# A change to a kernel

A Trainium2 kernel in raw Bass. Each change is traced through the code before it is run; then its result is given, and at the end why.

## The inputs

From the reference program:

~~~python
kernel_name = 'mk_macaron_d1_jaxref_r4_64ac9c'
~~~

The reference program's inputs, by name, type and shape:

~~~text
L0_attn_x: float32 [8, 512, 512]
L0_attn_Wq: float32 [512, 512]
L0_attn_Wk: float32 [512, 512]
L0_attn_Wv: float32 [512, 512]
L0_attn_Wo: float32 [512, 512]
L0_ffn_w_gate_up: float32 [4096, 512]
L0_ffn_w_proj: float32 [512, 2048]
~~~

## The kernel

This version passes the check below. Parts that the changes do not touch are left out, as marked.

~~~python
from contextlib import ExitStack
import math
import concourse.bass as bass
from concourse import mybir
F32 = mybir.dt.float32
F16 = mybir.dt.float16
BF16 = mybir.dt.bfloat16
U32 = mybir.dt.uint32
ALU = mybir.AluOpType
ACT = mybir.ActivationFunctionType
AX = mybir.AxisListType
RMAX = bass.bass_isa.ReduceOp.max
P = 128
HEADS = 32
LN_EPS = 1e-5
RMS_EPS = 2.0 ** -23
CLIP_MIN = 1.0011717677116394e-08
NEG = -2.0 ** 100
PROB_LOG2 = 15
def macaron(nc, x, Wq, Wk, Wv, Wo, w_gate_up, w_proj, out):
    B, S, D = x.shape
    H = w_proj.shape[1]
    KD, KH = D // P, H // P
    DK = D // HEADS
    NB = B * S // P
    BPS = S // P
    CH = 512
    NC = H // CH
# ... lines 29 to 32 left out
    RING = 8
    QRING = 3
    VW = 2 * DK + 1
    VS = VW + 1
# ... lines 37 to 42 left out
    NGU, NWP = 2 * H // 512, D // P
    NTU = NGU + NWP
    G64 = 32
    UNITS = [u for c in range(NC) for u in (c, NC + c)] + list(range(NGU, NTU))
    LN_A, XHAT_A, SPLIT_A = -5, -4, -2
    UP_A, SQ_A, ADD_A = 0, 4, 5
    LN_B, XHAT_B, SPLIT_B = 5, 6, 7
    Q_AT, K_AT, V_AT = 8, 9, 11
    SCORES = 12
    PROB = SCORES + 1
    PV = SCORES + 2
    NORM = PV + 1
    SPLIT_O, WO_AT = NORM + 7, 23
    LN_C, XHAT_C, SPLIT_C = 24, 25, 26
    UP_C, SQ_C, ADD_C = 28, 32, 33
    STEPS = 8 * (NB - 1) + ADD_C + 1
    with ExitStack() as ctx:
        def sb(name, shape, dt):
            return ctx.enter_context(nc.sbuf_tensor(name, shape, dt))
        def psum(name, shape):
            return ctx.enter_context(nc.psum_tensor(name, shape, F32))
        def sem(name):
            return ctx.enter_context(nc.semaphore(name))
# ... lines 66 to 69 left out
        ps_o = psum("ps_o", [P, CH])
# ... lines 71 to 75 left out
        Q, K, V, O = range(4)
# ... lines 77 to 79 left out
        xt = {s: sb(f"xt_{s}", [P, 2, KD, P], F16) for s in "ABC"}
# ... lines 81 to 93 left out
        o_norm = sb("o_norm", [P, D], F32)
        oh = sb("oh", [P, 2, D], F16)
        ot = sb("ot", [P, 2, KD, P], F16)
# ... lines 97 to 102 left out
        prob_bias = sb("prob_bias", [P, 1], F32)
        row_max = sb("row_max", [P, HEADS], F32)
        exp_bias = sb("exp_bias", [P, HEADS], F32)
# ... lines 106 to 120 left out
        neg_exp_scale = sb("neg_exp_scale", [P, 1], F32)
# ... lines 122 to 170 left out
        a_hi = sem("a_hi")
        a_lo = sem("a_lo")
# ... lines 173 to 175 left out
        p_q, p_k, p_v = sem("p_q"), sem("p_k"), sem("p_v")
        p_s = sem("p_s")
        p_pv = sem("p_pv")
        p_wo = sem("p_wo")
        a_xh = {s: sem(f"a_xh_{s}") for s in "ABC"}
        a_tanh = {s: sem(f"a_tanh_{s}") for s in "AC"}
        a_hh = {s: sem(f"a_hh_{s}") for s in "AC"}
        a_sq = {s: sem(f"a_sq_{s}") for s in "AC"}
        a_q, a_k, a_v = sem("a_q"), sem("a_k"), sem("a_v")
        a_exp = sem("a_exp")
        g_bias = sem("g_bias")
        a_ph = sem("a_ph")
        a_oh = sem("a_oh")
        g_xl = {s: sem(f"g_xl_{s}") for s in "ABC"}
        d_gate = {s: sem(f"d_gate_{s}") for s in "AC"}
        d_h = {s: sem(f"d_h_{s}") for s in "AC"}
        d_sqm = {s: sem(f"d_sqm_{s}") for s in "AC"}
        d_q, d_k, d_v = sem("d_q"), sem("d_k"), sem("d_v")
        d_mx = sem("d_mx")
        d_pl = sem("d_pl")
        g_ol = sem("g_ol")
        d_osum, d_rinv = sem("d_osum"), sem("d_rinv")
        d_on = sem("d_on")
        d_x1, d_x2, d_x3 = sem("d_x1"), sem("d_x2"), sem("d_x3")
        d_st = {s: sem(f"d_st_{s}") for s in "ABC"}
        d_mv = {s: sem(f"d_mv_{s}") for s in "ABC"}
        d_ve = {s: sem(f"d_ve_{s}") for s in "ABC"}
        g_xh = {s: sem(f"g_xh_{s}") for s in "ABC"}
        g_rstd = {s: sem(f"g_rstd_{s}") for s in "ABC"}
        g_rms = {s: sem(f"g_rms_{s}") for s in "AC"}
        d_hl = {s: sem(f"d_hl_{s}") for s in "AC"}
        g_acc = {s: sem(f"g_acc_{s}") for s in "AC"}
        g_fold = {s: sem(f"g_fold_{s}") for s in "AC"}
        g_fill = sem("g_fill")
        x_in = [sem(f"x_in{n}") for n in (0, 1)]
        x_out = sem("x_out")
        t_x = {s: sem(f"t_x_{s}") for s in "ABC"}
        t_q, t_k, t_o = sem("t_q"), sem("t_k"), sem("t_o")
        t_ph = [sem(f"t_ph{n}") for n in (0, 1)]
        t_pl = [sem(f"t_pl{n}") for n in (0, 1)]
        NCONST = 8
        def need(eng, s, n):
            if n > 0:
                eng.wait_ge(s, n)
        def block_at(step, offset):
            b, rest = divmod(step - offset, 8)
            return b if rest == 0 and 0 <= b < NB else None
        def group_at(step, offset):
            n = step - offset
            return (n // 8, n % 8) if 0 <= n < 8 * NB else (None, None)
        def groups_by(step, offset):
            return min(max(step - offset + 1, 0), 8 * NB)
        def ffn_at(step):
            b, c = divmod(step - UP_A, 8)
            if c < 4 and 0 <= b < NB:
                return "A", b, c
            b, c = divmod(step - UP_C, 8)
            if c < 4 and 0 <= b < NB:
                return "C", b, c
            return None, None, None
        def ffn_before(step):
            for t in range(step - 1, UP_A - 1, -1):
                if ffn_at(t)[0]:
                    return ffn_at(t)
            return None, None, None
        def added_before(step):
            for t in range(step - 2, UP_A - 1, -2):
                if ffn_at(t)[0] and ffn_at(t)[2] > 0:
                    return ffn_at(t)
            return None, None, None
        SPLITS = (("A", SPLIT_A), ("B", SPLIT_B), ("C", SPLIT_C))
        def split_free(eng, step, s):
            for t in range(step - 1, step - 9, -1):
                for of_s, offset in SPLITS:
                    b = block_at(t, offset)
                    if b is not None:
                        eng.wait_ge(t_x[of_s], 16 * (b + 1))
                        return
            eng.wait_ge(t_x["A"], 16)
        def xhat_free(eng, step):
            for t in range(step, step - 9, -1):
                for of_s, offset in SPLITS:
                    b = block_at(t, offset)
                    if b is not None:
                        eng.wait_ge(g_xl[of_s], b + 1)
                        return
            eng.wait_ge(g_xl["A"], 1)
        def slot(b):
            return stream[:, b % RING, :]
        def early_chunk(n, behind):
            c = (n - 2 - behind) // 2
            return c if (n - 2 - behind) % 2 == 0 and 0 <= c < NC else None
        def weight_half(step, behind):
            n = step - 2 - behind
            return n if 0 <= n < 8 else None
        def flat(ap):
            return ap.rearrange("p a b -> p (a b)")
        def head_view(ap):
            return ap.rearrange("p (h d) -> p h d", d=DK)
        def first_half(b):
            return 0 if b % BPS else 1
        def prob_part(ap, b):
            return ap[:, first_half(b):2, :, :]
        def prob_f32(b, g):
            return masked[:, g % 2, :, :].rearrange("p h (t k) -> p t h k", t=2)[:, first_half(b):2, :, :]
        block = ctx.enter_context(nc.Block())
        @block.sync
        def _(sp):
            def load_x(b):
                rows = slice(b * P, (b + 1) * P)
                sp.dma_start(slot(b), xf[rows, :]).then_inc(x_in[b % 2], 16)
            def transpose(dst, src, done):
                sp.dma_start_transpose(dst, src).then_inc(done, 16)
            def normalised_t(s, b, consumed, n):
                sp.wait_ge(g_xl[s], b + 1)
                need(sp, consumed, n)
                transpose(xt[s][:, :, :, :].rearrange("p a b c -> p (a b) c"), flat(xh[:, :, :]), t_x[s])
# ... lines 293 to 312 left out
            for step in range(STEPS + 1):
# ... lines 314 to 320 left out
                if b is not None:
# ... lines 322 to 326 left out
                    transpose(kt[:, :, b % BPS, :], k4[:, :, :, :].rearrange("p a b c -> p (a b c)"), t_k)
                b, g = group_at(step, PROB)
                if b is not None:
                    need(sp, p_pv, 8 * b + g - 1)
                    sp.wait_ge(a_ph, 8 * b + g + 1)
                    first = first_half(b)
                    transpose(pt[:, g % 2, 0, first:2, :, :].rearrange("p a b c -> p (a b) c"),
                              prob[:, g % 2, 0, first:2, :, :].rearrange("p a b c -> p (a b c)"), t_ph[g % 2])
                    sp.wait_ge(d_pl, 8 * b + g + 1)
                    transpose(pt[:, g % 2, 1, first:2, :, :].rearrange("p a b c -> p (a b) c"),
                              prob[:, g % 2, 1, first:2, :, :].rearrange("p a b c -> p (a b c)"), t_pl[g % 2])
                b = block_at(step, SPLIT_B)
                if b is not None:
                    normalised_t("B", b, p_v, b)
                b = block_at(step, SPLIT_C)
                if b is not None:
                    normalised_t("C", b, p_up["C"], 8 * b)
                b = block_at(step, SPLIT_A)
                if b is not None and b > 0:
                    normalised_t("A", b, p_up["A"], 8 * b)
                b = block_at(step, SPLIT_O)
                if b is not None:
                    sp.wait_ge(g_ol, b + 1)
                    need(sp, p_wo, b)
                    transpose(ot[:, :, :, :].rearrange("p a b c -> p (a b) c"), flat(oh[:, :, :]), t_o)
                b = block_at(step, ADD_C + 1)
                if b is not None:
                    sp.wait_ge(d_x3, b + 1)
                    sp.dma_start(of[b * P:(b + 1) * P, :], slot(b)).then_inc(x_out, 16)
                b = block_at(step, LN_A - 8)
                if b is not None and b >= 4:
                    if b < RING:
                        sp.wait_ge(a_tr, 2)
# ... lines 360 to 362 left out
                    load_x(b)
            sp.wait_ge(x_out, 16 * NB)
        @block.gpsimd
        def _(pool):
# ... lines 367 to 369 left out
            pool.memset(neg_half[:, :], -0.5).then_inc(consts, 1)
            pool.memset(prob_bias[:, :], PROB_LOG2 * math.log(2.0)).then_inc(consts, 1)
            pool.wait_ge(consts, 5)
            pool.affine_select(out=id32[:, :], in_=id32[:, :], compare_op=ALU.not_equal, fill=1.0, base=0,
# ... lines 374 to 379 left out
            def power(dst, src, ready, done, b):
                pool.wait_ge(ready, b + 1)
                pool.tensor_tensor(out=dst[:, :], in0=src[:, :], in1=neg_half[:, :], op=ALU.pow).then_inc(done, 1)
            def norm_apply(s, b):
                pool.wait_ge(g_rstd[s], b + 1)
                pool.tensor_scalar(xhat[:, :], slot(b), mean_var[s][:, 0:1], rstd[s][:, 0:1],
                                  ALU.subtract, ALU.mult).then_inc(g_xh[s], 1)
            def low(dst, src, hi, ready, n, done):
                pool.wait_ge(ready, n)
                pool.tensor_tensor(out=dst, in0=src, in1=hi, op=ALU.subtract).then_inc(done, 1)
            power(rstd["A"], var_eps["A"], d_ve["A"], g_rstd["A"], 0)
            norm_apply("A", 0)
            low(xh[:, 1, :], xhat[:, :], xh[:, 0, :], a_xh["A"], 1, g_xl["A"])
            pool.wait_ge(w_gmax, NGU + 1)
            pool.partition_all_reduce(gu_max[:, :], gu_absmax[:, :], P, RMAX).then_inc(w_gall, 1)
            def step_of(step):
                if step == 0:
                    for n in (0, 1):
                        pool.wait_ge(w_q[n], NTU // 2)
                    pool.memset(q4[:, :, :, 3, :], 0.0).then_inc(g_fill, 1)
                    pool.memset(k4[:, :, 3, :], 0.0).then_inc(g_fill, 1)
                if step == 2:
                    pool.wait_ge(a_mx, 4)
                    pool.partition_all_reduce(w_max[:, :], w_absmax[:, :], P, RMAX).then_inc(a_all, 1)
                if step == 6:
                    pool.wait_ge(d_h["A"], 2 * NC)
                    pool.memset(v[:, :, :, 2 * DK:VS], 1.0).then_inc(g_fill, 1)
                b = block_at(step, ADD_A)
                if b is not None:
                    power(rms_inv["A"], sq_mean["A"], d_sqm["A"], g_rms["A"], b)
                b = block_at(step, ADD_C)
                if b is not None:
                    power(rms_inv["C"], sq_mean["C"], d_sqm["C"], g_rms["C"], b)
                for s, offset in SPLITS:
                    b = block_at(step, offset)
                    if b is not None and (s != "A" or b > 0):
                        low(xh[:, 1, :], xhat[:, :], xh[:, 0, :], a_xh[s], b + 1, g_xl[s])
                b, g = group_at(step, SCORES)
                if b is not None:
                    pool.wait_ge(d_mx, 16 * b + 2 * g + 2)
                    need(pool, a_exp, 8 * (b - 1) + g + 1)
                    pool.tensor_scalar(exp_bias[:, 4 * g:4 * g + 4], row_max[:, 4 * g:4 * g + 4], neg_exp_scale[:, 0:1],
                                       prob_bias[:, 0:1], ALU.mult, ALU.add).then_inc(g_bias, 1)
                s, bf, c = ffn_at(step - 1)
                if s and c > 0:
                    pool.wait_ge(a_sq[s], 4 * bf + c + 1)
                    need(pool, g_acc[s], 3 * bf + c - 1)
                    pool.tensor_tensor(out=acc[s][:, :], in0=acc[s][:, :], in1=sq[:, (step - 1) % 2, :],
                                       op=ALU.add).then_inc(g_acc[s], 1)
                if s and c == 3:
                    pool.wait_ge(g_acc[s], 3 * bf + 3)
                    pool.tensor_tensor(out=acc[s][:, 0:256], in0=acc[s][:, 0:256], in1=acc[s][:, 256:512],
                                       op=ALU.add).then_inc(g_fold[s], 1)
                    pool.wait_ge(g_fold[s], 2 * bf + 1)
                    pool.tensor_tensor(out=acc[s][:, 0:P], in0=acc[s][:, 0:P], in1=acc[s][:, P:2 * P],
                                       op=ALU.add).then_inc(g_fold[s], 1)
                for s, offset in (("B", XHAT_B), ("C", XHAT_C), ("A", XHAT_A)):
                    b = block_at(step, offset)
                    if b is not None and (s != "A" or b > 0):
                        power(rstd[s], var_eps[s], d_ve[s], g_rstd[s], b)
                        xhat_free(pool, step)
                        norm_apply(s, b)
                b = block_at(step, SPLIT_O)
                if b is not None:
                    low(oh[:, 1, :], o_norm[:, :], oh[:, 0, :], a_oh, b + 1, g_ol)
            for step in range(STEPS):
                step_of(step)
        @block.scalar
        def _(act):
            def copy(dst, src, ready, n, done, scale=1.0):
                act.wait_ge(ready, n)
                act.activation(dst, src, ACT.Copy, scale=scale).then_inc(done, 1)
            def tanh_half(s, b, c, step):
                act.wait_ge(p_up[s], 8 * b + 2 * c + 1)
                act.activation(hid[:, step % 2, :], ps_g[:, :], ACT.Tanh,
                               scale=0.5 * 2.0 ** -XS_LOG2).then_inc(a_tanh[s], 1)
            def magnitudes(n):
                act.wait_ge(w_in[n % 2], 16 * (n // 2 + 1))
                need(act, w_q[(n - 3) % 2], (n - 3) // 2 + 1)
                act.activation(w_abs[n % 3], w_raw[n % 2], ACT.Abs).then_inc(w_mag, 1)
            def signs(n):
                act.activation(w_sign[n % 3], w_raw[n % 2], ACT.Sign).then_inc(w_parts, 1)
            def spread(n):
                act.wait_ge(w_grp, n + 1)
                need(act, w_dif, n)
                act.activation(w_wide.rearrange("p (g k) -> p g k", g=G64),
                               grp_scale[:, n % 2, :].unsqueeze(2).to_broadcast([P, G64, 64]),
                               ACT.Copy).then_inc(w_spread, 1)
            def store(n):
                u = UNITS[n]
                act.wait_ge(w_tr, n + 1)
                dst = (wgu_t[:, :, u * 512:(u + 1) * 512] if u < NGU else
                       wp_t[:, :, (u - NGU) * P:(u - NGU + 1) * P])
                k = dst.shape[1] // 2
                for half in (0, 1):
                    t = act.activation(dst[:, k * half:k * half + k, :],
                                       ps_w[n % 2][half].bitcast(BF16).rearrange("p (a b) -> p a b", a=k), ACT.Copy)
                t.then_inc(w_st, 1)
            def attention_weight(n):
                m, k = n // 2, slice(n % 2 * 2, n % 2 * 2 + 2)
                act.wait_ge(a_tr, n + 1)
                act.wait_ge(sc_step, 7)
                act.activation(wat_hi[m][:, k, :], ps_s[:, 0:2 * CH].rearrange("p (k d) -> p k d", k=2), ACT.Copy,
                               scale=w_scale[:, m:m + 1]).then_inc(a_hi, 1)
            copy(xh[:, 0, :], xhat[:, :], g_xh["A"], 1, a_xh["A"])
            magnitudes(0)
            for n in range(NTU + 2):
# ... lines 487 to 497 left out
            def step_of(step):
# ... lines 499 to 501 left out
                if b is not None:
                    need(act, t_q, 16 * (b - 1))
                    if b == 0:
                        act.wait_ge(g_fill, 2)
                    copy(q4[:, b % 2, :, 0:3:2, :],
                         head_view(ps_m[:, :]).unsqueeze(2).to_broadcast([P, HEADS, 2, DK]), p_q, b + 1, a_q,
                         2.0 ** -QK_LOG2)
                b = block_at(step, K_AT + 1)
                if b is not None:
                    need(act, t_k, 16 * b)
                    copy(k4[:, :, 0:2, :], head_view(ps_m[:, :]).unsqueeze(2).to_broadcast([P, HEADS, 2, DK]),
                         p_k, b + 1, a_k, 2.0 ** -QK_LOG2)
                b = block_at(step, V_AT + 1)
                if b is not None:
                    need(act, p_pv, 8 * (b - 2))
                    if b == 0:
                        act.wait_ge(g_fill, 3)
                    copy(v[:, b % BPS, :, 0:DK], head_view(ps_m[:, :]), p_v, b + 1, a_v, 2.0 ** -V_LOG2)
                for s, offset in SPLITS:
                    b = block_at(step, offset)
                    if b is not None and (s != "A" or b > 0):
                        split_free(act, step, s)
                        copy(xh[:, 0, :], xhat[:, :], g_xh[s], b + 1, a_xh[s])
                s, b, c = ffn_at(step)
                if s and not (s == "A" and b == 0):
                    tanh_half(s, b, c, step)
                b, g = group_at(step, SCORES)
                if b is not None:
                    act.wait_ge(g_bias, 8 * b + g + 1)
                    for h in range(4):
                        p = masked[:, g % 2, h, P * first_half(b):2 * P]
                        t = act.activation(p, p, ACT.Exp, bias=exp_bias[:, 4 * g + h:4 * g + h + 1],
                                           scale=exp_scale[:, 0:1])
                    t.then_inc(a_exp, 1)
                b = block_at(step, SPLIT_O)
                if b is not None:
                    need(act, t_o, 16 * b)
                    copy(oh[:, 0, :], o_norm[:, :], d_on, 4 * b + 4, a_oh)
                s, bf, c = ffn_at(step)
                if s:
                    sb_, bb, cb = ffn_before(step - 2)
                    if sb_:
                        need(act, p_dn[sb_], 4 * bb + cb + 1)
                    copy(h_hi[:, step % 3, :], hid[:, step % 2, :], d_h[s],
                         4 * bf + c + 1 + (NC if s == "A" else 0), a_hh[s])
                    if c == 0:
                        need(act, p_sq[s], bf)
                    sa, ba, ca = added_before(step)
                    if c > 0 and sa:
                        act.wait_ge(g_acc[sa], 3 * ba + ca)
                    squares = acc[s][:, :] if c == 0 else sq[:, step % 2, :]
                    act.activation(squares, hid[:, step % 2, :], ACT.Square).then_inc(a_sq[s], 1)
                b, g = group_at(step, SCORES)
                if b is not None:
                    act.wait_ge(a_exp, 8 * b + g + 1)
                    need(act, t_ph[g % 2], 16 * (4 * b + g // 2))
                    act.activation(prob_part(prob[:, g % 2, 0, :, :, :], b), prob_f32(b, g), ACT.Copy).then_inc(a_ph, 1)
            for step in range(STEPS):
                step_of(step)
        @block.vector
        def _(dve):
            dve.wait_ge(consts, NCONST)
            dve.tensor_copy(idb[:, :], id32[:, :]).then_inc(ids, 1)
            def scales(n):
                dve.wait_ge(w_mag, n + 1)
                dve.tensor_reduce(grp_sum[:, n % 2, :], w_abs[n % 3].rearrange("p (g k) -> p g k", g=G64), AX.X,
                                  ALU.add).then_inc(w_sum, 1)
                dve.wait_ge(w_sum, n + 1)
                need(dve, w_spread, n - 1)
                dve.tensor_scalar(grp_scale[:, n % 2, :], grp_sum[:, n % 2, :], 1.0 / 64, CLIP_MIN,
                                  ALU.mult, ALU.max).then_inc(w_grp, 1)
                if UNITS[n] < NGU:
                    dve.wait_ge(w_grp, n + 1)
# ... lines 575 to 579 left out
            def quantise(n):
# ... lines 581 to 586 left out
                dve.wait_ge(w_kp, n + 1)
                dve.tensor_tensor(out=diff, in0=w, in1=diff, op=ALU.add).then_inc(w_step, 1)
                dve.wait_ge(w_step, 2 * n + 1)
                dve.tensor_tensor(out=diff, in0=diff, in1=w_keep, op=ALU.mult).then_inc(w_step, 1)
                dve.wait_ge(w_step, 2 * n + 2)
                dve.wait_ge(w_parts, n + 1)
                need(dve, w_tr, n - 1)
                dve.tensor_tensor(out=w_tern[n % 2], in0=diff, in1=w_sign[n % 3], op=ALU.mult).then_inc(w_q[n % 2], 1)
            def hidden_scale():
                dve.wait_ge(w_gall, 1)
# ... lines 597 to 599 left out
                dve.tensor_scalar(gu_prod[:, :], gu_pow2[:, 0:1], gu_pow2[:, 1:2], 2.0 ** 6, ALU.mult,
                                  ALU.mult).then_inc(fs_step, 1)
                dve.wait_ge(fs_step, 2)
                dve.reciprocal(h_scale[:, :], gu_prod[:, :]).then_inc(fs_step, 1)
                dve.wait_ge(fs_step, 3)
                dve.tensor_scalar(h_scale_u[:, :], h_scale[:, :], 0.5 * 2.0 ** (-2 * XS_LOG2), None,
                                  ALU.mult).then_inc(fs_step, 1)
                dve.tensor_tensor(out=h_scale2[:, :], in0=h_scale[:, :], in1=h_scale[:, :],
                                  op=ALU.mult).then_inc(fs_step, 1)
                dve.wait_ge(fs_step, 5)
                dve.tensor_scalar(rms_eps[:, :], h_scale2[:, :], 4.0 * RMS_EPS, None, ALU.mult).then_inc(fs_step, 1)
                dve.wait_ge(fs_step, 6)
            def largest(m):
                dve.wait_ge(a_in[m], 16)
                dve.tensor_reduce(w_absmax[:, m:m + 1], at_raw[m], AX.XY, ALU.max,
                                  apply_absolute_value=True).then_inc(a_mx, 1)
            def attention_scales():
# ... lines 617 to 623 left out
                dve.wait_ge(sc_step, 3)
                dve.tensor_scalar(w_scale[:, :], w_rec[:, :], 2.0 ** WS_LOG2, None, ALU.mult).then_inc(sc_step, 1)
                dve.tensor_scalar(neg_exp_scale[:, :], w_pow2[:, Q:Q + 1], w_pow2[:, K:K + 1],
                                  -2.0 ** (2 * (QK_LOG2 - XS_LOG2 - WS_LOG2)) / math.sqrt(DK),
                                  ALU.mult, ALU.mult).then_inc(sc_step, 1)
                dve.tensor_scalar(exp_scale[:, :], w_pow2[:, Q:Q + 1], w_pow2[:, K:K + 1],
                                  2.0 ** (2 * (QK_LOG2 - XS_LOG2 - WS_LOG2)) / math.sqrt(DK),
                                  ALU.mult, ALU.mult).then_inc(sc_step, 1)
                dve.tensor_scalar(out_scale[:, :], w_pow2[:, V:V + 1], w_pow2[:, O:O + 1],
                                  2.0 ** (V_LOG2 - XS_LOG2 - 2 * WS_LOG2), ALU.mult, ALU.mult).then_inc(sc_step, 1)
                dve.wait_ge(sc_step, 7)
            def attention_weight(n):
                m, k = n // 2, slice(n % 2 * 2, n % 2 * 2 + 2)
                dve.wait_ge(a_hi, n + 1)
                dve.scalar_tensor_tensor(out=wat_lo[m][:, k, :], in0=ps_s[:, 0:2 * CH].rearrange("p (k d) -> p k d", k=2),
                                         scalar=w_scale[:, m:m + 1], in1=wat_hi[m][:, k, :], op0=ALU.mult,
                                         op1=ALU.subtract).then_inc(a_lo, 1)
            def norm_stats(s, b, ready, n):
                dve.wait_ge(ready, n)
                dve.bn_stats(st6[s][:, :], slot(b)).then_inc(d_st[s], 1)
                dve.wait_ge(d_st[s], b + 1)
                dve.bn_aggr(mean_var[s][:, :], st6[s][:, :]).then_inc(d_mv[s], 1)
                dve.wait_ge(d_mv[s], b + 1)
                dve.tensor_scalar(var_eps[s][:, :], mean_var[s][:, 1:2], LN_EPS, 2.0 ** (-2 * XS_LOG2), ALU.add,
                                  ALU.mult).then_inc(d_ve[s], 1)
            def take_lo(dst, src, hi, ready, n, done):
                dve.wait_ge(ready, n)
                dve.tensor_tensor(out=dst, in0=src, in1=hi, op=ALU.subtract).then_inc(done, 1)
            def take_scaled_lo(dst, src, hi, ready, n, done, scale):
                dve.wait_ge(ready, n)
                dve.scalar_tensor_tensor(out=dst, in0=src, scalar=scale, in1=hi, op0=ALU.mult,
                                         op1=ALU.subtract).then_inc(done, 1)
            def gated(s, b, c, step):
                dve.wait_ge(a_tanh[s], 4 * b + c + 1)
                dve.scalar_tensor_tensor(out=hid[:, step % 2, :], in0=hid[:, step % 2, :], scalar=1.0,
                                         in1=ps_g[:, :], op0=ALU.add, op1=ALU.mult).then_inc(d_gate[s], 1)
            def hidden(s, b, c, dst, step, scale):
                dve.wait_ge(d_gate[s], 4 * b + c + 1)
                dve.wait_ge(p_up[s], 8 * b + 2 * c + 2)
                dve.scalar_tensor_tensor(out=dst, in0=ps_u[:, :], scalar=scale, in1=hid[:, step % 2, :],
                                         op0=ALU.mult, op1=ALU.mult).then_inc(d_h[s], 1)
            def masked_max(b, g):
                need(dve, d_pl, 8 * b + g - 1)
                need(dve, g_bias, 8 * (b - 1) + g + 1)
                first = 0 if b % BPS else P
                for o in range(2):
                    dve.wait_ge(p_s, 16 * b + 2 * g + o + 1)
                    for pair in range(2):
                        hd = 4 * g + 2 * pair + o
                        m = dve.tensor_tensor_reduce(masked[:, g % 2, 2 * pair + o, first:2 * P],
                                                     ps_s[:, o * CH + pair * 2 * P + first:o * CH + (pair + 1) * 2 * P],
                                                     mask[:, first:2 * P], 1.0, NEG, ALU.add, ALU.max,
                                                     row_max[:, hd:hd + 1])
                    m.then_inc(d_mx, 1)
            def normalise_o(b, ct):
                dve.wait_ge(p_pv, 8 * b + 2 * ct + 2)
                o = ps_o[:, 0:8 * VW].rearrange("p (h t) -> p h t", h=8)
                parts = o[:, :, 0:2 * DK].rearrange("p h (t d) -> p h d t", t=2)
                dve.tensor_reduce(o_sum[:, :, :], parts, AX.X, ALU.add).then_inc(d_osum, 1)
                dve.reciprocal(row_inv[:, :].unsqueeze(2), o[:, :, 2 * DK:VW]).then_inc(d_rinv, 1)
                dve.wait_ge(d_osum, 4 * b + ct + 1)
                dve.wait_ge(d_rinv, 4 * b + ct + 1)
                need(dve, g_ol, b)
                dve.tensor_tensor(out=head_view(o_norm[:, ct * P:(ct + 1) * P]), in0=o_sum[:, :, :],
                                  in1=row_inv[:, :].unsqueeze(2).to_broadcast([P, 8, DK]),
                                  op=ALU.mult).then_inc(d_on, 1)
            def square_mean(s, b):
                dve.wait_ge(p_sq[s], b + 1)
                dve.tensor_scalar(sq_mean[s][:, :], ps_sq, 4.0 / H, rms_eps[:, 0:1], ALU.mult,
                                  ALU.add).then_inc(d_sqm[s], 1)
            def add_ffn(s, b, done):
                dve.wait_ge(p_dn[s], 4 * b + 4)
                dve.wait_ge(g_rms[s], b + 1)
                dve.scalar_tensor_tensor(out=slot(b), in0=ps_y[s][:, :], scalar=rms_inv[s][:, 0:1], in1=slot(b),
                                         op0=ALU.mult, op1=ALU.add).then_inc(done, 1)
            norm_stats("A", 0, x_in[0], 16)
            for n in range(NTU + 1):
# ... lines 701 to 710 left out
            def step_of(step):
                if step == 2:
                    attention_scales()
                if weight_half(step, 1) is not None:
                    attention_weight(weight_half(step, 1))
                b = block_at(step, SQ_C + 1)
                if b is not None:
                    square_mean("C", b)
                b = block_at(step, SQ_A + 1)
                if b is not None:
                    square_mean("A", b)
                b, g = group_at(step, SCORES)
                if b is not None:
                    masked_max(b, g)
                b = block_at(step, Q_AT + 1)
                if b is not None:
                    take_scaled_lo(q4[:, b % 2, :, 1, :], head_view(ps_m[:, :]), q4[:, b % 2, :, 0, :], a_q, b + 1,
                                   d_q, 2.0 ** -QK_LOG2)
                b = block_at(step, K_AT + 1)
                if b is not None:
                    take_scaled_lo(k4[:, :, 2, :], head_view(ps_m[:, :]), k4[:, :, 0, :], a_k, b + 1, d_k,
                                   2.0 ** -QK_LOG2)
                b = block_at(step, V_AT + 1)
                if b is not None:
                    take_scaled_lo(v[:, b % BPS, :, DK:2 * DK], head_view(ps_m[:, :]), v[:, b % BPS, :, 0:DK],
                                   a_v, b + 1, d_v, 2.0 ** -V_LOG2)
                b, g = group_at(step, PROB)
                if b is not None:
                    need(dve, t_pl[g % 2], 16 * (4 * b + g // 2))
                    take_lo(prob_part(prob[:, g % 2, 1, :, :, :], b), prob_f32(b, g),
                            prob_part(prob[:, g % 2, 0, :, :, :], b), a_ph, 8 * b + g + 1, d_pl)
                s, bf, c = ffn_at(step)
                first = s == "A" and bf == 0
                if s and not first:
                    gated(s, bf, c, step)
                b = block_at(step, WO_AT + 1)
                if b is not None:
                    dve.wait_ge(p_wo, b + 1)
                    dve.scalar_tensor_tensor(out=slot(b), in0=ps_m[:, :], scalar=out_scale[:, 0:1], in1=slot(b),
                                             op0=ALU.mult, op1=ALU.add).then_inc(d_x2, 1)
                b, g = group_at(step, NORM)
                if b is not None and g % 2:
                    normalise_o(b, g // 2)
                if s:
                    so, bo, co = ffn_before(step - 1)
                    if so:
                        need(dve, d_hl[so], 4 * bo + co + 1)
                        dve.wait_ge(a_sq[so], 4 * bo + co + 1)
                    if first:
                        dve.tensor_scalar(hid[:, step % 2, :], h_first[:, c, :], h_scale[:, 0:1], None,
                                          ALU.mult).then_inc(d_h["A"], 1)
                    else:
                        hidden(s, bf, c, hid[:, step % 2, :], step, h_scale_u[:, 0:1])
                if step in (0, 1):
                    for m in ((Q, K), (V, O))[step]:
                        largest(m)
                b = block_at(step, ADD_A)
                if b is not None:
                    add_ffn("A", b, d_x1)
                b = block_at(step, ADD_C)
                if b is not None:
                    add_ffn("C", b, d_x3)
                b = block_at(step, LN_B)
                if b is not None:
                    norm_stats("B", b, d_x1, b + 1)
                b = block_at(step, LN_C)
                if b is not None:
                    norm_stats("C", b, d_x2, b + 1)
                b = block_at(step, LN_A)
                if b is not None and b > 0:
                    norm_stats("A", b, x_in[b % 2], 16 * (b // 2 + 1))
                if s:
                    take_lo(h_lo[:, step % 3, :], hid[:, step % 2, :], h_hi[:, step % 3, :], a_hh[s], 4 * bf + c + 1,
                            d_hl[s])
            for step in range(STEPS):
                step_of(step)
        @block.tensor
        def _(pe):
            pe.wait_ge(ids, 1)
            def up(s, c, half, bank):
                for j in range(4):
                    at = half * H + (4 * c + j) * P
                    for k in range(KD):
                        for part in (0, 1):
                            t = pe.matmul(bank[:, j * P:(j + 1) * P], wgu_t[:, k, at:at + P], xt[s][:, part, k, :],
                                          start=(k == 0 and part == 0), stop=(k == KD - 1 and part == 1))
                t.then_inc(p_up[s], 1)
            def attention_weight(n):
                m = n // 2
                pe.wait_ge(a_in[m], 16)
                need(pe, a_hi, n)
                need(pe, a_lo, n)
                for k in range(2):
                    for a in range(4):
                        row = (n % 2 * 2 + k) * P
                        t = pe.transpose(ps_s[:, k * CH + a * P:k * CH + (a + 1) * P], at_raw[m][:, a, row:row + P],
                                         id32[:, :])
                t.then_inc(a_tr, 1)
            def square_sum(s):
                t = pe.matmul(ps_sq, acc[s][:, 0:P], ones[:, :], start=True, stop=True)
                t.then_inc(p_sq[s], 1)
            def project(m, tokens, done):
                for k in range(KD):
                    for n, (part, w) in enumerate(((0, wat_hi), (0, wat_lo), (1, wat_hi))):
                        t = pe.matmul(ps_m[:, :], tokens[:, part, k, :], w[m][:, k, :], start=(k == 0 and n == 0),
                                      stop=(k == KD - 1 and n == 2))
                t.then_inc(done, 1)
            def scores(b, g):
# ... lines 819 to 830 left out
            def down(s, b, c, step):
                for part, ready in ((h_hi, a_hh[s]), (h_lo, d_hl[s])):
                    pe.wait_ge(ready, 4 * b + c + 1)
                    for j in range(4):
                        t = pe.matmul(ps_y[s][:, :], part[:, (step - 1) % 3, j * P:(j + 1) * P], wp_t[:, 4 * c + j, :],
                                      start=(c == 0 and j == 0 and part is h_hi), stop=(c == 3 and j == 3 and part is h_lo))
                t.then_inc(p_dn[s], 1)
            def prob_v(b, g):
                place = b % BPS
                for pair in range(2):
                    for o in range(2):
                        hd = 4 * g + 2 * pair + o
                        at = hd % 8 * VW
                        products = [(half, part) for half in ((0, 1) if place else (1,)) for part in (0, 1)]
                        for n, (half, part) in enumerate(products):
                            t = pe.matmul(ps_o[:, at:at + VW], pt[:, g % 2, part, half, 2 * pair + o, :],
                                          v[:, place - 1 + half, hd, 0:VW], start=(n == 0), stop=(n == len(products) - 1))
                t.then_inc(p_pv, 1)
# ... lines 849 to 868 left out
            def step_of(step):
                b, g = group_at(step, SCORES)
                if b is not None:
                    if step == SCORES:
                        pe.wait_ge(a_lo, 8)
                    need(pe, d_mx, 2 * groups_by(step - 1, SCORES))
                    if g == 0:
                        pe.wait_ge(t_q, 16 * (b + 1))
# ... lines 877 to 879 left out
                sb_, bb, cb = ffn_before(step)
                first = s == "A" and b == 0
                if s and not first:
                    if c == 0:
                        pe.wait_ge(t_x[s], 16 * (b + 1))
                    if sb_ == "A" and bb == 0:
                        pe.wait_ge(d_h["A"], NC)
                    else:
                        pe.wait_ge(d_gate[sb_], 4 * bb + cb + 1)
                    up(s, c, 0, ps_g)
                if s and not first:
                    pe.wait_ge(d_h[sb_], 4 * bb + cb + 1 + (NC if sb_ == "A" and bb > 0 else 0))
                    up(s, c, 1, ps_u)
                s, b, c = ffn_at(step - 1)
                if s:
                    if c == 0:
                        need(pe, d_x1 if s == "A" else d_x3, b)
                    down(s, b, c, step)
                b, g = group_at(step, PV)
                if b is not None:
                    pe.wait_ge(t_ph[g % 2], 16 * (4 * b + g // 2 + 1))
                    pe.wait_ge(t_pl[g % 2], 16 * (4 * b + g // 2 + 1))
                    if g == 0:
                        pe.wait_ge(d_v, b + 1)
                    if g % 2 == 0:
                        need(pe, d_on, 4 * b + g // 2)
                    for sq_s, offset in (("A", SQ_A), ("C", SQ_C)):
                        bs = block_at(step - 1, offset)
                        if bs is not None:
                            pe.wait_ge(d_sqm[sq_s], bs + 1)
                    prob_v(b, g)
                b = block_at(step, SQ_C)
                if b is not None:
                    need(pe, d_sqm["A"], min(b + 4, NB))
                    pe.wait_ge(g_fold["C"], 2 * b + 2)
                    square_sum("C")
                b = block_at(step, SQ_A)
                if b is not None:
                    need(pe, d_sqm["C"], b - 3)
                    need(pe, d_sqm["A"], b)
                    pe.wait_ge(g_fold["A"], 2 * b + 2)
                    square_sum("A")
                b = block_at(step, Q_AT)
                if b is not None:
                    pe.wait_ge(t_x["B"], 16 * (b + 1))
                    need(pe, d_x2, b - 1)
                    need(pe, d_v, b)
                    if b == 0:
                        pe.wait_ge(a_hi, 2)
                        pe.wait_ge(a_lo, 2)
                    project(Q, xt["B"], p_q)
# ... lines 931 to 943 left out
                    project(V, xt["B"], p_v)
                b = block_at(step, WO_AT)
                if b is not None:
                    pe.wait_ge(t_o, 16 * (b + 1))
                    need(pe, d_v, min(b + 2, NB))
                    need(pe, d_x2, b)
                    project(O, ot, p_wo)
                if weight_half(step, 0) is not None:
                    attention_weight(weight_half(step, 0))
            for step in range(STEPS):
                step_of(step)
_INS=['L0_attn_x','L0_attn_Wq','L0_attn_Wk','L0_attn_Wv','L0_attn_Wo','L0_ffn_w_gate_up','L0_ffn_w_proj']
def kernel(**inputs):
    import numpy as _np
    import concourse.bacc as _bacc
    from concourse import mybir as _mybir
    from concourse.bass_utils import run_bass_kernel_spmd as _run
    nc=_bacc.Bacc("TRN2",target_bir_lowering=False,num_devices=1)
    arrays,args={},[]
    for name in _INS:
        a=_np.ascontiguousarray(inputs[name])
        arrays[f"in_{name}_dram"]=a
        args.append(nc.dram_tensor(f"in_{name}_dram",a.shape,_mybir.dt.from_np(a.dtype),kind="ExternalInput").ap())
    args.append(nc.dram_tensor("out_0_dram",(8,512,512),_mybir.dt.float32,kind="ExternalOutput").ap())
# ... lines 968 to 971 left out
~~~

## The check

Each version is built for the chip and then run in the instruction-level simulator with its race detector on. The run must end, and the outputs must be finite and agree with the reference within bounds. A version can fail by a data race, a semaphore race, a deadlock, NaN or inf, wrong values, a read of memory that it has not written, or a refusal by the build. The simulator fills memory that was never written with NaN and refuses most reads of bytes that still belong to an earlier tile.

## Change 1, to the kernel above

~~~diff
--- before.py
+++ after.py
@@ -183,7 +183,7 @@
         a_sq = {s: sem(f"a_sq_{s}") for s in "AC"}
         a_q, a_k, a_v = sem("a_q"), sem("a_k"), sem("a_v")
         a_exp = sem("a_exp")
-        g_bias = sem("g_bias")
+        d_bias = sem("d_bias")
         a_ph = sem("a_ph")
         a_oh = sem("a_oh")
         g_xl = {s: sem(f"g_xl_{s}") for s in "ABC"}
@@ -193,7 +193,7 @@
         d_q, d_k, d_v = sem("d_q"), sem("d_k"), sem("d_v")
         d_mx = sem("d_mx")
         d_pl = sem("d_pl")
-        g_ol = sem("g_ol")
+        d_ol = sem("d_ol")
         d_osum, d_rinv = sem("d_osum"), sem("d_rinv")
         d_on = sem("d_on")
         d_x1, d_x2, d_x3 = sem("d_x1"), sem("d_x2"), sem("d_x3")
@@ -346,7 +346,7 @@
                     normalised_t("A", b, p_up["A"], 8 * b)
                 b = block_at(step, SPLIT_O)
                 if b is not None:
-                    sp.wait_ge(g_ol, b + 1)
+                    sp.wait_ge(d_ol, b + 1)
                     need(sp, p_wo, b)
                     transpose(ot[:, :, :, :].rearrange("p a b c -> p (a b) c"), flat(oh[:, :, :]), t_o)
                 b = block_at(step, ADD_C + 1)
@@ -414,12 +414,6 @@
                     b = block_at(step, offset)
                     if b is not None and (s != "A" or b > 0):
                         low(xh[:, 1, :], xhat[:, :], xh[:, 0, :], a_xh[s], b + 1, g_xl[s])
-                b, g = group_at(step, SCORES)
-                if b is not None:
-                    pool.wait_ge(d_mx, 16 * b + 2 * g + 2)
-                    need(pool, a_exp, 8 * (b - 1) + g + 1)
-                    pool.tensor_scalar(exp_bias[:, 4 * g:4 * g + 4], row_max[:, 4 * g:4 * g + 4], neg_exp_scale[:, 0:1],
-                                       prob_bias[:, 0:1], ALU.mult, ALU.add).then_inc(g_bias, 1)
                 s, bf, c = ffn_at(step - 1)
                 if s and c > 0:
                     pool.wait_ge(a_sq[s], 4 * bf + c + 1)
@@ -439,9 +433,6 @@
                         power(rstd[s], var_eps[s], d_ve[s], g_rstd[s], b)
                         xhat_free(pool, step)
                         norm_apply(s, b)
-                b = block_at(step, SPLIT_O)
-                if b is not None:
-                    low(oh[:, 1, :], o_norm[:, :], oh[:, 0, :], a_oh, b + 1, g_ol)
             for step in range(STEPS):
                 step_of(step)
         @block.scalar
@@ -525,18 +516,18 @@
                 s, b, c = ffn_at(step)
                 if s and not (s == "A" and b == 0):
                     tanh_half(s, b, c, step)
+                b = block_at(step, SPLIT_O)
+                if b is not None:
+                    need(act, t_o, 16 * b)
+                    copy(oh[:, 0, :], o_norm[:, :], d_on, 4 * b + 4, a_oh)
                 b, g = group_at(step, SCORES)
                 if b is not None:
-                    act.wait_ge(g_bias, 8 * b + g + 1)
+                    act.wait_ge(d_bias, 8 * b + g + 1)
                     for h in range(4):
                         p = masked[:, g % 2, h, P * first_half(b):2 * P]
                         t = act.activation(p, p, ACT.Exp, bias=exp_bias[:, 4 * g + h:4 * g + h + 1],
                                            scale=exp_scale[:, 0:1])
                     t.then_inc(a_exp, 1)
-                b = block_at(step, SPLIT_O)
-                if b is not None:
-                    need(act, t_o, 16 * b)
-                    copy(oh[:, 0, :], o_norm[:, :], d_on, 4 * b + 4, a_oh)
                 s, bf, c = ffn_at(step)
                 if s:
                     sb_, bb, cb = ffn_before(step - 2)
@@ -664,7 +655,7 @@
                                          op0=ALU.mult, op1=ALU.mult).then_inc(d_h[s], 1)
             def masked_max(b, g):
                 need(dve, d_pl, 8 * b + g - 1)
-                need(dve, g_bias, 8 * (b - 1) + g + 1)
+                need(dve, d_bias, 8 * (b - 1) + g + 1)
                 first = 0 if b % BPS else P
                 for o in range(2):
                     dve.wait_ge(p_s, 16 * b + 2 * g + o + 1)
@@ -683,7 +674,7 @@
                 dve.reciprocal(row_inv[:, :].unsqueeze(2), o[:, :, 2 * DK:VW]).then_inc(d_rinv, 1)
                 dve.wait_ge(d_osum, 4 * b + ct + 1)
                 dve.wait_ge(d_rinv, 4 * b + ct + 1)
-                need(dve, g_ol, b)
+                need(dve, d_ol, b)
                 dve.tensor_tensor(out=head_view(o_norm[:, ct * P:(ct + 1) * P]), in0=o_sum[:, :, :],
                                   in1=row_inv[:, :].unsqueeze(2).to_broadcast([P, 8, DK]),
                                   op=ALU.mult).then_inc(d_on, 1)
@@ -722,6 +713,10 @@
                 b, g = group_at(step, SCORES)
                 if b is not None:
                     masked_max(b, g)
+                    dve.wait_ge(d_mx, 16 * b + 2 * g + 2)
+                    need(dve, a_exp, 8 * (b - 1) + g + 1)
+                    dve.tensor_scalar(exp_bias[:, 4 * g:4 * g + 4], row_max[:, 4 * g:4 * g + 4], neg_exp_scale[:, 0:1],
+                                      prob_bias[:, 0:1], ALU.mult, ALU.add).then_inc(d_bias, 1)
                 b = block_at(step, Q_AT + 1)
                 if b is not None:
                     take_scaled_lo(q4[:, b % 2, :, 1, :], head_view(ps_m[:, :]), q4[:, b % 2, :, 0, :], a_q, b + 1,
@@ -739,6 +734,9 @@
                     need(dve, t_pl[g % 2], 16 * (4 * b + g // 2))
                     take_lo(prob_part(prob[:, g % 2, 1, :, :, :], b), prob_f32(b, g),
                             prob_part(prob[:, g % 2, 0, :, :, :], b), a_ph, 8 * b + g + 1, d_pl)
+                b, g = group_at(step, NORM)
+                if b is not None and g % 2:
+                    normalise_o(b, g // 2)
                 s, bf, c = ffn_at(step)
                 first = s == "A" and bf == 0
                 if s and not first:
@@ -748,9 +746,6 @@
                     dve.wait_ge(p_wo, b + 1)
                     dve.scalar_tensor_tensor(out=slot(b), in0=ps_m[:, :], scalar=out_scale[:, 0:1], in1=slot(b),
                                              op0=ALU.mult, op1=ALU.add).then_inc(d_x2, 1)
-                b, g = group_at(step, NORM)
-                if b is not None and g % 2:
-                    normalise_o(b, g // 2)
                 if s:
                     so, bo, co = ffn_before(step - 1)
                     if so:
@@ -764,6 +759,9 @@
                 if step in (0, 1):
                     for m in ((Q, K), (V, O))[step]:
                         largest(m)
+                b = block_at(step, SPLIT_O)
+                if b is not None:
+                    take_lo(oh[:, 1, :], o_norm[:, :], oh[:, 0, :], a_oh, b + 1, d_ol)
                 b = block_at(step, ADD_A)
                 if b is not None:
                     add_ffn("A", b, d_x1)
@@ -895,6 +893,48 @@
                     if c == 0:
                         need(pe, d_x1 if s == "A" else d_x3, b)
                     down(s, b, c, step)
+                b = block_at(step, SQ_C)
+                if b is not None:
+                    need(pe, d_sqm["A"], min(b + 4, NB))
+                    pe.wait_ge(g_fold["C"], 2 * b + 2)
+                    square_sum("C")
+                b = block_at(step, SQ_A)
+                if b is not None:
+                    need(pe, d_sqm["C"], b - 3)
+                    need(pe, d_sqm["A"], b)
+                    pe.wait_ge(g_fold["A"], 2 * b + 2)
+                    square_sum("A")
+                b = block_at(step, Q_AT)
+                if b is not None:
+                    pe.wait_ge(t_x["B"], 16 * (b + 1))
+                    need(pe, d_x2, b - 1)
+                    need(pe, d_v, b)
+                    if b == 0:
+                        pe.wait_ge(a_hi, 2)
+                        pe.wait_ge(a_lo, 2)
+                    project(Q, xt["B"], p_q)
+                b = block_at(step, K_AT)
+                if b is not None:
+                    pe.wait_ge(a_q, b + 1)
+                    pe.wait_ge(d_q, b + 1)
+                    if b == 0:
+                        pe.wait_ge(a_lo, 4)
+                    project(K, xt["B"], p_k)
+                b = block_at(step, V_AT)
+                if b is not None:
+                    pe.wait_ge(a_k, b + 1)
+                    pe.wait_ge(d_k, b + 1)
+                    if b == 0:
+                        pe.wait_ge(a_lo, 6)
+                    project(V, xt["B"], p_v)
+                b = block_at(step, WO_AT)
+                if b is not None:
+                    pe.wait_ge(t_o, 16 * (b + 1))
+                    need(pe, d_v, min(b + 2, NB))
+                    need(pe, d_x2, b)
+                    project(O, ot, p_wo)
+                if weight_half(step, 0) is not None:
+                    attention_weight(weight_half(step, 0))
                 b, g = group_at(step, PV)
                 if b is not None:
                     pe.wait_ge(t_ph[g % 2], 16 * (4 * b + g // 2 + 1))
@@ -908,48 +948,6 @@
                         if bs is not None:
                             pe.wait_ge(d_sqm[sq_s], bs + 1)
                     prob_v(b, g)
-                b = block_at(step, SQ_C)
-                if b is not None:
-                    need(pe, d_sqm["A"], min(b + 4, NB))
-                    pe.wait_ge(g_fold["C"], 2 * b + 2)
-                    square_sum("C")
-                b = block_at(step, SQ_A)
-                if b is not None:
-                    need(pe, d_sqm["C"], b - 3)
-                    need(pe, d_sqm["A"], b)
-                    pe.wait_ge(g_fold["A"], 2 * b + 2)
-                    square_sum("A")
-                b = block_at(step, Q_AT)
-                if b is not None:
-                    pe.wait_ge(t_x["B"], 16 * (b + 1))
-                    need(pe, d_x2, b - 1)
-                    need(pe, d_v, b)
-                    if b == 0:
-                        pe.wait_ge(a_hi, 2)
-                        pe.wait_ge(a_lo, 2)
-                    project(Q, xt["B"], p_q)
-                b = block_at(step, K_AT)
-                if b is not None:
-                    pe.wait_ge(a_q, b + 1)
-                    pe.wait_ge(d_q, b + 1)
-                    if b == 0:
-                        pe.wait_ge(a_lo, 4)
-                    project(K, xt["B"], p_k)
-                b = block_at(step, V_AT)
-                if b is not None:
-                    pe.wait_ge(a_k, b + 1)
-                    pe.wait_ge(d_k, b + 1)
-                    if b == 0:
-                        pe.wait_ge(a_lo, 6)
-                    project(V, xt["B"], p_v)
-                b = block_at(step, WO_AT)
-                if b is not None:
-                    pe.wait_ge(t_o, 16 * (b + 1))
-                    need(pe, d_v, min(b + 2, NB))
-                    need(pe, d_x2, b)
-                    project(O, ot, p_wo)
-                if weight_half(step, 0) is not None:
-                    attention_weight(weight_half(step, 0))
             for step in range(STEPS):
                 step_of(step)
 _INS=['L0_attn_x','L0_attn_Wq','L0_attn_Wk','L0_attn_Wv','L0_attn_Wo','L0_ffn_w_gate_up','L0_ffn_w_proj']
~~~

### Trace

1. The diff in order.
- Semaphores `g_bias` and `g_ol` become `d_bias` and `d_ol`. The SP wait before the `ot` transpose becomes `d_ol, b + 1`.
- Pool loses the `exp_bias` tensor_scalar and the `low(oh[:, 1...])` call.
- ACT: the `oh[:, 0, :]` copy moves ahead of the Exp, and the Exp waits on `d_bias`.
- DVE: waits renamed in `masked_max` and `normalise_o`. The `exp_bias` op now follows `masked_max`. `normalise_o` moves ahead of `gated` and the WO add. `take_lo(oh...)` is added after `largest`.
- PE: the blocks SQ_C, SQ_A, Q, K, V, WO and the weight halves move ahead of the PV block. `ps_sq`, `ps_m`, `ps_s` and `ps_o` are touched.

2. Renames. The printed users of `g_bias` were ACT's Exp, `masked_max` and Pool, and the users of `g_ol` were SP, `normalise_o` and Pool. All are renamed or removed. Both semaphores have one incrementing engine, DVE, so the counts stay 8b+g+1 and b+1.

3. `exp_bias` on DVE. Do its inputs exist? `row_max` is closed by `dve.wait_ge(d_mx, 16 * b + 2 * g + 2)`, an explicit wait on the same engine, which the Trainium skill's VectorE page names among the things that remove a stale read-after-write. `neg_exp_scale` is closed by `dve.wait_ge(sc_step, 7)`, and `prob_bias` by `dve.wait_ge(consts, NCONST)`. The two [P,1] scalars are both F32, so they are legal together. Overwriting `exp_bias` is guarded by `a_exp, 8 * (b - 1) + g + 1`, carried over from Pool.

4. `oh` low half on DVE. It waits `a_oh, b + 1`. ACT raised that after `need(act, t_o, 16 * b)`, so the previous transpose has read both halves. `o_norm` is complete because ACT waited `d_on, 4 * b + 4`. Overwriting `o_norm` waits on `d_ol, b`, which follows `a_oh`, so ACT's read is covered as well.

5. Does the new ACT order deadlock? SPLIT_O = 22 and NORM = 15, so for b=0 at step 22 ACT waits for `d_on` 4, produced by `normalise_o(0, 3)` in DVE step 22. Ahead of that call DVE runs `masked_max(1, 2)`, the bias op (no `a_exp` need of this step) and the PROB `take_lo`, which waits on `a_ph` from ACT step 21. None needs ACT step 22. At step 30, `tanh_half` precedes the copy, and DVE's `gated` follows `normalise_o`. DVE's `take_lo(oh)` needs only `a_oh`. No cycle appears.

6. Does the new PE order deadlock? `normalise_o` at DVE step T waits for PV of PE step T-1, now last in that step. PE step T-1 may wait on DVE step T-1: at step 9, K waits on `a_q` and `d_q`, which come from ACT and DVE step 9 ahead of anything needing PV of step 9. At step 8b+8, Q needs `d_x2, b - 1`, from DVE step 8b+8. The `normalise_o` before that add needs PV of step 8b+7, already issued ahead. WO at 23 needs `t_o`, which comes from `d_ol` in DVE step 22. Everything progresses on the printed lines.

7. Where does `ps_sq` live? Its allocation is left out. The printed widths count banks of 512 fp32: `ps_g` 1, `ps_u` 1, `ps_m` 1, `ps_s[:, 0:2 * CH]` 2, `ps_o` 1, and `ps_y` for A and C, 512 wide each, 2. That makes 8, the full PSUM. All are filled except `ps_o`: DK = 512/32 = 16 and VW = 33, so 8·33 = 264 of its 512 columns are used. `ps_sq` is passed without a slice, as an AP, and PV itself waits on `d_sqm`, which makes sense only if `ps_sq` is in the `ps_o` bank. Thus the spare columns of that bank hold it.

8. The bank must then keep PE and DVE apart. The Trainium skill's PSUM page says that a TensorE write and a VectorE access to the same bank and quadrant at once is a collision even at different columns, so semaphores must guard by bank.

9. First question: is `square_sum` ordered after `normalise_o`'s read? Take T=20, with b=2 for SQ_A. PV there is group 6 of block 0, and DVE step 20 runs `normalise_o(0, 2)`, reading `ps_o`. In the old order PV first did `need(pe, d_on, 3)`, so the matmul into `ps_sq` followed that read. Now `square_sum("A")` is reached with only `d_sqm["C"]` (no need, since b-3 = -1), `d_sqm["A"]` 2 and `g_fold["A"]` 6. The fold comes from Pool and depends on `a_sq` of ffn step 19. Earlier in PE step 20, `down` waits on `a_hh` and `d_hl` of ffn step 19, i.e. DVE step 19, and the scores wait covers `d_mx` through step 19 (lines inside `scores` are left out). Nothing there waits for `d_on` 3 of DVE step 20. So the `ps_o` reads of `normalise_o(0, 2)` and the PE write into the same bank are unordered.

10. Second question: is `square_mean` ordered with PV? At T=20 `square_sum` raises `p_sq["A"]` to 3 and PE proceeds to `prob_v(0, 6)`. PV's guard uses `block_at(step - 1, offset)`: for step 19 it finds neither SQ_A nor SQ_C, so no `d_sqm` wait happens. DVE step 21 runs `square_mean("A", 2)` after `p_sq` 3 alone. It reads `ps_sq` while the 16 or so matmuls of PV 20 may be writing `ps_o`. In the old order `p_sq` followed PV 20 on PE, and PV 21 waited on `d_sqm`. The guard now protects PV 21 only.

11. Could something order step 10 by chance? PV 20 waits on `d_on` 3 from DVE step 20. DVE then needs nothing from PV 20 until `normalise_o` at step 22. So `square_mean` at step 21 floats freely against PV 20. The same occurs each SQ step, T ≡ 4 (A) and T ≡ 0 (C, from 32), where PV has an even group.

12. Other moves. `ps_m` projections keep their waits (`d_x2`, `d_v`, `a_q`, `d_q`, `a_k`, `d_k`). The weight halves run in steps 2 to 9, before PV starts at 14. Accumulation bits are safe: PV groups of one region complete inside one `prob_v`, so `start=True` in `square_sum` interrupts none.

13. Weighing. No deadlock, semaphore race or uninitialised read is visible. Two unordered PE/DVE pairs on the shared `ps_o` bank appear first around step 20, and no semaphore closes either. The remaining doubt is the unseen `ps_sq` line, though the bank count leaves little room. The forecast is a data race in the form of a PSUM bank conflict.

Verdict before the run: it fails with a data race (chance of passing: 6 in 100).

### Result

The version failed with a data race.

~~~text
PsumBankConflict: PSUM bank conflict (core 0): DVE READ(ps_o) and the earlier PE WRITE(ps_o) both use PSUM bank 6, partitions 0-31, and nothing orders them: the earlier instruction is PE instruction #1279 and engine DVE is only synchronized with PE instructions through #1270.
Prior Instruction I-18123 :  PE Matmult wait:S[g_fold_A]>=6 out=[dt.float32@ps_o_set+511:[[512, 128], [1, 1]]] in=[dt.float32@ones_set:[[1, 128], [1, 1]], dt.float32@acc_A_set:[[512, 128], [1, 128]]] start_tensor_calc=True stop_tensor_calc=True tile_size=(128, 128) tile_position=(0, 0)  update:S[p_sq_A]++1
Current Instruction I-9003 : DVE TensorReduce wait:S[p_pv]>=6 out=[dt.float32@o_sum_set:[[128, 128], [1, 128]]] in=[dt.float32@ps_o_set:[[512, 128], [33, 8], [1, 16], [16, 2]]] op=AluOpType.add axis=AxisListType.X  update:S[d_osum]++1
~~~

## Trying a fix

Step 9 found it: `g_fold_A` >= 6 is `square_sum("A")` at step 20, writing `ps_o_set+511`; `p_pv` >= 6 is `normalise_o(0, 2)`, in bank 6. Both square sums must follow PV, inheriting its `d_on` wait and closing step 10's pair; the projections may stay ahead.

~~~diff
--- before.py
+++ after.py
@@ -894,15 +894,4 @@
                         need(pe, d_x1 if s == "A" else d_x3, b)
                     down(s, b, c, step)
-                b = block_at(step, SQ_C)
-                if b is not None:
-                    need(pe, d_sqm["A"], min(b + 4, NB))
-                    pe.wait_ge(g_fold["C"], 2 * b + 2)
-                    square_sum("C")
-                b = block_at(step, SQ_A)
-                if b is not None:
-                    need(pe, d_sqm["C"], b - 3)
-                    need(pe, d_sqm["A"], b)
-                    pe.wait_ge(g_fold["A"], 2 * b + 2)
-                    square_sum("A")
                 b = block_at(step, Q_AT)
                 if b is not None:
@@ -949,4 +938,15 @@
                             pe.wait_ge(d_sqm[sq_s], bs + 1)
                     prob_v(b, g)
+                b = block_at(step, SQ_C)
+                if b is not None:
+                    need(pe, d_sqm["A"], min(b + 4, NB))
+                    pe.wait_ge(g_fold["C"], 2 * b + 2)
+                    square_sum("C")
+                b = block_at(step, SQ_A)
+                if b is not None:
+                    need(pe, d_sqm["C"], b - 3)
+                    need(pe, d_sqm["A"], b)
+                    pe.wait_ge(g_fold["A"], 2 * b + 2)
+                    square_sum("A")
             for step in range(STEPS):
                 step_of(step)
~~~

PV's even groups wait for the last `normalise_o` read before `square_sum` writes, `p_sq` then follows PV, and the next PV waits on `d_sqm`. The new risk is a deadlock from projections or weight halves ahead of the sums. Their waits need nothing from the same step's `p_sq`, which `square_mean` uses a step later. A hidden fault in the moved ACT or DVE work, or in left-out lines, remains possible but looks unlikely. Chance of passing: 87 in 100.

The patched version passed the check.

The run confirms that the blocks can be split, with projections and weight halves ahead of PV; no chip ran it. The patch cures the fault and gives up the square sums' place ahead of PV. "Both square sums must follow PV" is too strong: left ahead, they could instead be given a `d_on` wait, and that step's PV a `d_sqm` wait. No printed line shows a further place to mend.

## Why change 1 failed

The deciding rule, from the Trainium skill's PSUM page, is that a TensorE write and a VectorE access may not meet in one bank and quadrant, even at disjoint columns. Before change 1, `need(pe, d_on, 4 * b + g // 2)` in PV stood ahead of `square_sum` on PE. A chip would be harmed if the accesses overlap: the page reports an error status and wrong read data (not run).

The trace in hindsight. The forecast was right, by the right cause. Step 9 decided it and named the exact pair.

Step 10 is false in "the 16 or so matmuls": PV 20 has b = 0, so `place` is 0, giving 2 products × 4 heads = 8. Step 11's "each SQ step" holds only with its clause that PV has an even group: PV runs only from step 14 to step 269 (8·32 groups), so steps 4 and 12 and the C steps 272 and 280 are exempt. Its "needs nothing from PV 20" likely overlooks `masked_max` at step 21, whose `p_s` likely follows PV 20; `square_mean` precedes it, so the hazard stands.

Step 7 inferred `ps_sq`'s place from the printed widths, since its allocation is left out; the message confirms it. The second hazard, `square_mean` against PV 20, was not reported; the patched version closes it, since `p_sq` follows PV 20 there and PV 21 waits for `d_sqm`.

To carry over. When matmul blocks are reordered on PE, list the waits that each block inherited from the one before it, and check them by PSUM bank and quadrant, not by column, for every other engine that reads or writes there.
